# A change to a kernel

A Trainium2 kernel in raw Bass. Each change is traced through the code before it is run; then its result is given, and at the end why.

## The inputs

From the reference program:

~~~python
kernel_name = 'mk_xattn_ffn_d2_seqx_r8_87a907'
~~~

The reference program's inputs, by name, type and shape:

~~~text
x: float32 [16, 128, 128]
ctx_1024: float32 [16, 128, 128]
L0_xattn_Wq: float32 [128, 128]
L0_xattn_bq: float32 [128]
L0_xattn_Wk: float32 [128, 128]
L0_xattn_bk: float32 [128]
L0_xattn_Wv: float32 [128, 128]
L0_xattn_bv: float32 [128]
L0_xattn_Wo: float32 [128, 128]
L0_xattn_bo: float32 [128]
L0_ffn_gate_w: float32 [128, 8]
L0_ffn_gate_b: float32 [8]
L0_ffn_w1: float32 [8, 128, 512]
L0_ffn_b1: float32 [8, 512]
L0_ffn_w2: float32 [8, 512, 128]
L0_ffn_b2: float32 [8, 128]
L0_ffn_ws1: float32 [128, 512]
L0_ffn_bs1: float32 [512]
L0_ffn_ws2: float32 [512, 128]
L0_ffn_bs2: float32 [128]
L1_xattn_Wq: float32 [128, 1024]
L1_xattn_Wk: float32 [128, 1024]
L1_xattn_Wv: float32 [128, 1024]
L1_xattn_Wo: float32 [1024, 128]
L1_xattn_bo: float32 [128]
L1_ffn_Wg: float32 [8, 128]
L1_ffn_W1: float32 [8, 352, 128]
L1_ffn_W2: float32 [8, 352, 128]
L1_ffn_W3: float32 [8, 128, 352]
~~~

## The kernel

This version passes the check below. Parts that the changes do not touch are left out, as marked.

~~~python
from contextlib import ExitStack
import numpy as np
import concourse.bass as bass
from concourse import mybir
F32 = mybir.dt.float32
F32R = mybir.dt.float32r
U32 = mybir.dt.uint32
ALU = mybir.AluOpType
ACT = mybir.ActivationFunctionType
AX_X = mybir.AxisListType.X
B, S, D = 16, 128, 128
TOK = B * S
H = 16
HD0, HD1 = 8, 64
INNER1 = H * HD1
E = 8
HID0, HID1 = 512, 352
E0 = E + 1
EPS = 1e-5
GROUP = 512
NG = TOK // GROUP
BPG = GROUP // S
QUADS = H // 4
UNITS = QUADS * BPG
NU = NG * UNITS
AHEAD = 4
SLOTS = 6
SCALE0 = 1.0 / (D / H) ** 0.5
# ... lines 29 to 33 left out
WCOLS = max(WCOLS0, WCOLS1)
WCHUNK = WCOLS // 2
RING = 4
LAG = 3
def span(start, size):
    return slice(start, start + size) if isinstance(start, int) else bass.ds(start, size)
def until(eng, sem, value):
    if not isinstance(value, int) or value > 0:
        eng.wait_ge(sem, value)
def group(g):
    return slice(g * GROUP, (g + 1) * GROUP)
def tile(t):
    return slice(t * 128, (t + 1) * 128)
NORMS = [(2 * l + p, g) for l in range(2)
# ... lines 48 to 53 stand in the diff
              {"stats": 6, "power": 7, "scale": 8, "turn": 9, "copy": 10, "split": 11}]
def norm_at(l, n, stage):
    g, u = divmod(n, UNITS)
    at = []
# ... lines 58 to 91 left out
        self.psum, self.filled, self.read = psum, filled, read
        self.order = []
# ... lines 94 to 100 left out
def build(nc, a, out):
    gate_rows = nc.dram_tensor("gate_rows", [2, E, TOK], F32, kind="Internal").ap()
    with ExitStack() as ctx:
        def sb(name, shape, dt=F32, stack=ctx):
            return stack.enter_context(nc.sbuf_tensor(name, shape, dt))
        def sem(name):
            return ctx.enter_context(nc.semaphore(name))
        bank = [ctx.enter_context(nc.psum_tensor(f"bank{i}", [128, GROUP], F32)) for i in range(8)]
# ... lines 109 to 111 left out
        xt_hi, xt_lo = sb("xt_hi", [128, TOK], F32R), sb("xt_lo", [128, TOK], F32R)
# ... lines 113 to 116 left out
        zeros = sb("zeros", [128, WCHUNK])
# ... lines 118 to 134 left out
        w_hi = [sb(f"w_hi{i}", [128, WCOLS], F32R) for i in range(2)]
        w_lo = [sb(f"w_lo{i}", [128, WCOLS], F32R) for i in range(2)]
# ... lines 137 to 139 left out
        x_in, ct_in = [sem(f"x_in{g}") for g in range(NG)], [sem(f"ct_in{g}") for g in range(NG)]
        const_in, late_in, wo1_in = sem("const_in"), sem("late_in"), sem("wo1_in")
        dve, pool_own = sem("dve"), sem("pool_own")
        ct_split = sem("ct_split")
# ... lines 144 to 150 stand in the diff
        stored, finished = sem("stored"), sem("finished")
        dve_n = [0]
        def seq(ins):
            dve_n[0] += 1
            ins.then_inc(dve, 1)
            return dve_n[0]
        def norm_stats(v, phase, g):
# ... lines 158 to 160 left out
            elif phase == 2:
                v.wait_ge(bank7.read, bank7.done(("y", 0, g)))
            else:
                last = ("O", phase // 2, (g + 1) * BPG - 1)
                turns = layers[phase // 2][0].side_turns(*last[::2])
                v.wait_ge(turns.read, turns.done(last))
# ... lines 167 to 178 left out
        def norm_scale(v, phase, g):
            v.wait_ge(pow_done, NORM_NO[phase, g] + 1)
            for t in range(g * BPG, (g + 1) * BPG):
                ins = v.tensor_scalar(xn[:, tile(t)], x[:, tile(t)], meanvar[:, 2 * t:2 * t + 1],
                                      rstd[:, t:t + 1], ALU.subtract, ALU.mult)
            ins.then_inc(xn_ready, 1)
        def norm_turns(phase, g):
            return bank7 if (phase == 2 and g) or (phase == 3 and g < NG - 1) else bank6
        def norm_turn(pe, phase, g):
# ... lines 188 to 190 left out
            for b in range(BPG):
                ins = pe.transpose(turns.psum[:, tile(b)], xn[:, tile(g * BPG + b)], ident[:, :])
            ins.then_inc(turns.filled, 1)
        def norm_copy(act, phase, g):
            turns = norm_turns(phase, g)
            act.wait_ge(turns.filled, turns.upto(("norm", phase, g)))
            act.activation(xt[:, group(g)], turns.psum[:, :], ACT.Copy).then_inc(turns.read, 1)
        def norm_split(v, phase, g):
            turns = norm_turns(phase, g)
            v.wait_ge(turns.read, turns.done(("norm", phase, g)))
            k = seq(v.tensor_copy(xt_hi[:, group(g)], xt[:, group(g)]))
            v.wait_ge(dve, k)
            v.tensor_tensor(xt_lo[:, group(g)], xt[:, group(g)], xt_hi[:, group(g)].bitcast(F32),
                            ALU.subtract).then_inc(xt_ready, 1)
        def split_context(v, g):
            v.wait_ge(ct_in[g], 16)
            k = seq(v.tensor_copy(ct_hi[:, group(g)], ct[:, group(g)]))
            v.wait_ge(dve, k)
            v.tensor_tensor(ct_lo[:, group(g)], ct[:, group(g)], ct_hi[:, group(g)].bitcast(F32),
                            ALU.subtract).then_inc(ct_split, 1)
        def add_bias(p, phase, g):
            p.wait_ge(xn_ready, NORM_NO[phase, g] + 1)
            xv = x[:, group(g)].rearrange("p (b d) -> p b d", b=BPG)
            bb = bo[phase // 2][:, :].rearrange("p (o d) -> p o d", o=1).to_broadcast([128, BPG, D])
            p.tensor_tensor(xv, xv, bb, ALU.add).then_inc(bo_added, 1)
        def y_turn(pe, l, g):
            X = layers[l][1]
            pe.wait_ge(X.y_added, NG * (X.n - 2) + g + 1)
            until(pe, bank7.read, bank7.before(("y", l, g)))
            for b in range(BPG):
                ins = pe.transpose(bank[7][:, tile(b)], y[:, tile(g * BPG + b)], ident[:, :])
            ins.then_inc(bank7.filled, 1)
        def y_add(v, l, g):
            v.wait_ge(bank7.filled, bank7.upto(("y", l, g)))
            v.tensor_tensor(x[:, group(g)], bank[7][:, :], x[:, group(g)], ALU.add).then_inc(bank7.read, 1)
        def logits_tensor(pe, r):
            l, t0, nt = ROUTES[r]
            last = 2 * l + 1, (t0 + nt) // BPG - 1
            turns = norm_turns(*last)
            pe.wait_ge(turns.read, turns.done(("norm",) + last))
            until(pe, bank7.read, bank7.before(("logits", r)))
            for i in range(nt):
                ins = pe.matmul(bank[7][:, i * E:(i + 1) * E], xt[:, tile(t0 + i)], gw[l][:, :], start=True, stop=True)
            ins.then_inc(bank7.filled, 1)
        def rows_tensor(pe, r):
# ... lines 236 to 238 left out
            pe.transpose(bank[7][0:E * nt, 0:128], combine[:, 0:E * nt], ident[:, :]).then_inc(bank7.filled, 1)
        route_k = {}
        def route_vector(v, r, step):
# ... lines 242 to 249 left out
            if step == 1:
                v.wait_ge(bank7.read, bank7.done(("logits", r)))
            elif step:
                v.wait_ge(dve, route_k[0])
            if step == 0:
                v.wait_ge(bank7.filled, bank7.upto(("logits", r)))
                ps = bank[7][:, 0:nt * E].rearrange("p (t e) -> p t e", e=E)
                if l == 0:
                    bias = gb[:, :].rearrange("p (o e) -> p o e", o=1).to_broadcast([128, nt, E])
                    v.tensor_tensor(lg, ps, bias, ALU.add).then_inc(bank7.read, 1)
                else:
                    v.tensor_copy(lg, ps).then_inc(bank7.read, 1)
# ... lines 262 to 296 left out
        def rows_vector(v, r):
# ... lines 298 to 300 left out
            v.tensor_copy(combine_t[0:E * nt, :], bank[7][0:E * nt, 0:128]).then_inc(bank7.read, 1)
# ... lines 302 to 304 left out
        def route_sync(sp, r):
            l, t0, nt = ROUTES[r]
            sp.wait_ge(bank7.read, bank7.done(("rows", r)))
# ... lines 308 to 311 left out
        class Attention:
            def __init__(self, l, stack):
                self.l = l
                n = f"{l}"
                s = lambda name: sem(name + n)
                self.w_loaded = s("w_loaded")
                self.scored, self.maxed, self.exped = s("scored"), s("maxed"), s("exped")
# ... lines 319 to 321 left out
                self.cleared = s("cleared")
                self.keys_v, self.keys_p, self.keys_high = s("keys_v"), s("keys_p"), s("keys_high")
                b_ = lambda name, shape, dt=F32: sb(name + n, shape, dt, stack)
# ... lines 325 to 345 stand in the diff
                self.side_at = side_jobs(l)
                self.out_per = 4 if l == 0 else 2
            def early_sides(self, n):
                early = self.l == 0 or n % UNITS == 0 or len(self.side_at[n]) > 1
                return [job for job in self.side_at[n] if job[0] == "V" and early]
# ... lines 351 to 360 left out
            def side_turns(self, name, item):
                spare = name == "V" and item < BPG or name == "O" and item >= BPG * (NG - 1)
# ... lines 363 to 369 left out
        def three(pe, ps, w_hi, w_lo, m_hi, m_lo):
            pe.matmul(ps, w_lo, m_hi, start=True, stop=False)
            pe.matmul(ps, w_hi, m_lo, start=False, stop=False)
            return pe.matmul(ps, w_hi, m_hi, start=False, stop=True)
# ... lines 374 to 388 left out
        def keys_low(v, A, block, job):
            turns = A.qk_turns(block, job)
            v.wait_ge(A.keys_high, 4 * block + job + 1)
            v.tensor_tensor(by_batch(A.k_lo[block % 2], job), turns.psum[:, :].rearrange("p (b s) -> p b s", b=BPG),
                            by_batch(A.k_hi[block % 2], job).bitcast(F32), ALU.subtract).then_inc(turns.read, 1)
        def att_tensor(pe, A):
            l = A.l
            def qk_job(block, job):
# ... lines 397 to 404 left out
                else:
                    pe.wait_ge(bank6.read, bank6.done(("norm", 0, g)))
                pe.matmul(turns.psum[:, :], A.w[w][:, :], (xt if w == "q" else ct)[:, group(g)],
                          start=True, stop=True).then_inc(turns.filled, 1)
            def side_job(name, item):
# ... lines 410 to 412 left out
                if name == "V" and l == 0:
                    t = item
                    pe.wait_ge(ct_in[t // BPG], 16)
                    ins = pe.matmul(side_ps, ct[:, t * S:(t + 1) * S], A.w["v"][:, :], start=True, stop=True)
                elif name == "V":
# ... lines 418 to 420 left out
                    for k in range(2):
                        c = tile(g * BPG + b + k)
                        ins = three(pe, side_ps[:, k * 256:(k + 1) * 256], ct_hi[:, c], ct_lo[:, c], wv_hi[:, w], wv_lo[:, w])
                else:
                    g, b = divmod(item, BPG)
                    pe.wait_ge(A.out_copied, (g + 1) * UNITS // A.out_per - (1 if l and b < 2 else 0))
                    parts = QUADS if l == 0 else 8
                    for i in range(parts):
                        at = A.ot_slot(g, i) * GROUP
                        ins = pe.matmul(side_ps, A.ot[:, at + b * S:at + (b + 1) * S],
                                        A.wo[:, i * D:(i + 1) * D], start=(i == 0), stop=(i == parts - 1))
                ins.then_inc(turns.filled, 1)
            def score(n):
# ... lines 434 to 442 left out
                else:
                    turns = A.qk_turns(block, 3)
                    pe.wait_ge(turns.read, turns.done(("qk", l, block, 3)))
                    pe.wait_ge(xt_ready, SPLIT_NO[2, g] + 1)
                until(pe, A.exped, n - 1)
                keys = slice(b * 512, (b + 1) * 512)
                if l == 0:
                    ins = pe.matmul(ps[:, :], A.q[g % 2][:, tile(b)], A.k[block % 2][:, keys], start=True, stop=True)
                else:
                    t, k_hi, k_lo = tile(g * BPG + b), A.k_hi[block % 2], A.k_lo[block % 2]
                    ins = three(pe, ps[:, :], xt_hi[:, t], xt_lo[:, t], k_hi[:, keys], k_lo[:, keys])
                ins.then_inc(A.scored, 1)
            def turn(n):
                pe.wait_ge(A.normed, n + 1)
                if n < 2:
                    spare = (bank2, bank3)[n]
                    pe.wait_ge(spare.read, len(spare.order))
                if n > 1:
                    pe.wait_ge(*A.copied(n - 2))
                for j in range(4):
                    ins = pe.transpose(bank[2 + n % 2][:, j * 128:(j + 1) * 128],
                                       A.p[n % SLOTS][:, j * 128:(j + 1) * 128], ident[:, :])
                ins.then_inc(A.turned, 1)
            def weigh(n):
# ... lines 467 to 476 left out
                pe.wait_ge(turns.read, turns.done(("V", l, v_item)))
                pt = A.pt[n % 2]
                for j in range(4):
                    if l == 0:
                        at = (b * H + 4 * quad + j) * 32
                        ins = pe.matmul(ps[32 * j:32 * j + 32, b * 128:(b + 1) * 128], A.v[:, at:at + 32],
                                        pt[:, j * 128:(j + 1) * 128], start=True, stop=True)
                    else:
# ... lines 485 to 487 left out
                        ins = pe.matmul(ps[64 * half:64 * half + 64, col:col + 128],
                                        A.v[block % 2][:, at:at + 64],
                                        pt[:, j * 128:(j + 1) * 128], start=True, stop=True)
                ins.then_inc(A.weighed, 1)
            if l == 0:
                pe.wait_ge(A.w_loaded, 16 * A.n_loads)
            else:
                pe.wait_ge(wo1_in, 16)
                pe.wait_ge(aw_split, 2)
                pe.wait_ge(bank6.read, bank6.done(("head", H - 1)))
                pe.wait_ge(layers[0][1].hi_done, layers[0][1].per * E0)
# ... lines 499 to 516 left out
            if l:
                pe.wait_ge(layers[0][1].y_added, NG * (E0 - 1))
            for n in range(NU + 2):
                if n + 4 < NU:
                    score(n + 4)
                if n < NU:
                    turn(n)
                    for job in A.qk_at(n):
                        qk_job(*job)
# ... lines 526 to 531 stand in the diff
                    for job in A.late_sides(n):
                        side_job(*job)
                for item in norm_at(l, n, "turn"):
                    norm_turn(pe, *item)
# ... lines 536 to 544 left out
        def att_scalar(act, A):
            l = A.l
            def exps(n):
# ... lines 548 to 550 left out
                for j in range(4):
                    col = (n % SLOTS) * 4 + j
                    ins = act.activation(A.p[n % SLOTS][:, j * 128:(j + 1) * 128],
                                         bank[n % 2][:, j * 128:(j + 1) * 128], ACT.Exp,
                                         bias=negmax[:, col:col + 1], scale=1.0, accum_out=total[:, col:col + 1])
                ins.then_inc(A.exped, 1)
            def copy_out(n):
                act.wait_ge(A.turned, n + 1)
                until(act, A.weighed, n - 1)
                act.activation(A.pt[n % 2][:, :], bank[2 + n % 2][:, :], ACT.Copy).then_inc(A.turned_a, 1)
            def qk_copy(block, job):
# ... lines 562 to 564 left out
                g, turns, w = block // QUADS, A.qk_turns(block, job), "kq"[job]
                act.wait_ge(turns.filled, turns.upto(("qk", l, block, job)))
                out_, bias, scale = ((A.q, A.bq_scaled, SCALE0) if w == "q" else (A.all_k, A.bias["k"], 1.0))
                until(act, A.scored, UNITS * (g - 1))
# ... lines 569 to 579 stand in the diff
                    qk_copy(1, job)
                if job == 0:
                    exps(1)
            exps(2)
            for n in range(NU + 1):
# ... lines 585 to 587 left out
                if n + 3 < NU:
# ... lines 589 to 591 left out
                        qk_copy(*job)
                for item in norm_at(l, n, "copy"):
                    norm_copy(act, *item)
                if n and (l or (n - 1) % 2 == 0):
# ... lines 596 to 605 stand in the diff
                until(p, A.scored, BPG * (block - 1))
                kk = A.k[block % 2][:, :].rearrange("p (b h s) -> p b h s", b=BPG, h=4)[:, :, j, :]
                ins = p.tensor_tensor(kk, A.all_k[g % 2][:, :].rearrange("p (b s) -> p b s", b=BPG),
                                      masks[:, 4 * quad + j:4 * quad + j + 1].rearrange("p (b s) -> p b s", b=1)
                                      .to_broadcast([128, BPG, S]), ALU.mult)
                if j == 3:
                    ins.then_inc(A.keys_p, 1)
            if l == 0:
# ... lines 614 to 620 stand in the diff
                pr = A.p[n % SLOTS][:, :].rearrange("p (h s) -> p h s", h=4)
                p.tensor_tensor(pr, pr, rtotal[:, s:s + 4].rearrange("p (h o) -> p h o", o=1).to_broadcast([128, 4, 128]),
# ... lines 623 to 628 stand in the diff
                    add_bias(p, *item)
                if 8 <= n < 8 + 8 * 4 and n % 4 == 0:
                    e, piece = divmod((n - 8) // 4, 4)
                    split_weights(p, layers[l][1], e, e, piece // 2, piece % 2)
        def att_vector(v, A):
# ... lines 634 to 640 left out
            def invert(n):
                v.wait_ge(A.exped, n + 1)
# ... lines 643 to 645 left out
            def copy_out(n):
                v.wait_ge(A.turned, n + 1)
                until(v, A.weighed, n - 1)
                v.tensor_copy(A.pt[n % 2][:, :], bank[2 + n % 2][:, :]).then_inc(A.turned_v, 1)
            def out_copy(chunk):
# ... lines 651 to 657 left out
                if l == 0:
                    v.tensor_copy(A.ot[:, group(A.ot_slot(g, c))], ps[:, :]).then_inc(A.out_copied, 1)
# ... lines 660 to 664 left out
            def head_keys(block, j):
                g, quad = divmod(block, QUADS)
                v.wait_ge(bank6.read, bank6.done(("qk", 0, QUADS * g, 0)))
                until(v, A.scored, BPG * (block - 1))
                kk = A.k[block % 2][:, :].rearrange("p (b h s) -> p b h s", b=BPG, h=4)[:, :, j, :]
                ins = v.tensor_scalar(kk, A.all_k[g % 2][:, :].rearrange("p (b s) -> p b s", b=BPG),
                                      masks[:, 4 * quad + j:4 * quad + j + 1], None, ALU.mult)
                if j == 1:
                    ins.then_inc(A.keys_v, 1)
            def side(name, item):
# ... lines 675 to 677 left out
                if name == "V" and l == 0:
                    b = item % BPG
                    until(v, A.weighed, UNITS * (item // BPG) - BPG + b + 1 if item >= BPG else 0)
                    if item < BPG:
                        v.wait_ge(A.cleared, 1)
                    vv = A.v[:, b * 512:(b + 1) * 512].rearrange("p (h c) -> p h c", h=H)[:, :, 0:HD0]
                    v.tensor_tensor(vv, side_ps.rearrange("p (h c) -> p h c", h=H),
                                    A.bv[:, :].rearrange("p (h c) -> p h c", h=H), ALU.add).then_inc(turns.read, 1)
                elif name == "V":
                    block, b = divmod(item, BPG)
                    until(v, A.weighed, item + 1 - 8 + 1)
                    v.tensor_copy(A.v[block % 2][:, b * 256:(b + 2) * 256], side_ps).then_inc(turns.read, 1)
                else:
                    t = item
                    xs = x[:, t * D:(t + 1) * D]
                    v.wait_ge(bo_added, NG * l + t // BPG + 1)
                    v.tensor_tensor(xs, side_ps, xs, ALU.add).then_inc(turns.read, 1)
# ... lines 695 to 711 left out
            for n in range(NU + 3):
# ... lines 713 to 730 left out
                if "rows_copy" in steps:
                    rows_vector(v, r)
                if 0 in steps:
# ... lines 734 to 741 stand in the diff
                    if item[0]:
                        norm_split(v, *item)
                for item in norm_at(l, n, "stats"):
# ... lines 745 to 747 left out
                for step in steps:
                    if isinstance(step, int) and step:
                        route_vector(v, r, step)
            for job in A.side_at[NU]:
                side(*job)
        class Experts:
            def __init__(self, l, stack):
                self.l = l
                n = f"_x{l}"
                s = lambda name: sem(name + n)
# ... lines 758 to 763 stand in the diff
                self.at = {w: k * hid for k, w in enumerate(names)}
# ... lines 765 to 774 stand in the diff
                self.route = 0 if l == 0 else NG
                self.logits_at, self.rows_at = (5, 13) if l == 0 else (6, 10)
# ... lines 777 to 783 stand in the diff
                self.gate_part_in = [s(f"gate_part{g}_in") for g in range(NG)]
                self.h_ps, self.acted, self.multiplied = s("h_ps"), s("acted"), s("multiplied")
                self.hi_done, self.lo_done, self.h_used = s("hi_done"), s("lo_done"), s("h_used")
                self.y_added, self.y_read = s("y_added"), s("y_read")
            def heads_at(self, first, j):
                return {14 + 2 * i: i for i in range(H // 2)}.get(j) if first and self.l == 0 else None
            def keys_at(self, last, j):
                return {2: 0, 4: 1, 6: 2, 9: 3}.get(j) if last and self.l == 0 else None
            def w(self, halves, i, name, cols, rows=128):
                return halves[i][0:rows, self.at[name] + cols.start:self.at[name] + cols.stop]
# ... lines 794 to 809 left out
        def ffn_sync(sp, X):
            def body(pair, n):
                for i in range(n):
                    s = 2 * pair + i
                    load_weights(sp, X, s)
                    if X.l == 0:
                        sp.wait_ge(X.hi_done, X.per * (s - 1))
# ... lines 817 to 834 left out
        def split_weights(p, X, e, i, chunk, low):
            c = slice(chunk * X.cols // 2, (chunk + 1) * X.cols // 2)
            if not low:
# ... lines 838 to 840 left out
                p.tensor_tensor(w_hi[i][:, c], w_raw[:, c], zeros[:, 0:X.cols // 2], ALU.add).then_inc(X.rounded, 1)
                return
            p.wait_ge(X.rounded, 2 * e + chunk + 1)
            p.tensor_tensor(w_lo[i][:, c], w_raw[:, c], w_hi[i][:, c].bitcast(F32), ALU.subtract).then_inc(X.raw_split, 1)
        def ffn_pool(p, X):
# ... lines 846 to 855 left out
            body((X.n - 1) // 2, 2 - X.n % 2)
            if X.l == 0:
                p.wait_ge(aw_in, 48)
# ... lines 859 to 865 stand in the diff
        def head_weights_tensor(pe, X, i):
            pe.wait_ge(aw_in, 48)
            for k, turns in enumerate((bank7, bank6)):
                rows = slice(HD1 * k, HD1 * (k + 1))
                until(pe, turns.read, turns.before(("head", 2 * i + k)))
                pe.matmul(turns.psum[:, 0:D], X.aw_raw["k"][rows, tile(i)], X.aw_raw["q"][rows, tile(i)],
                          start=True, stop=True).then_inc(turns.filled, 1)
        def head_weights_vector(v, i):
            for k, turns in enumerate((bank7, bank6)):
                c = tile(2 * i + k)
                v.wait_ge(turns.filled, turns.upto(("head", 2 * i + k)))
                done = seq(v.tensor_scalar(wkq_hi[:, c], turns.psum[:, 0:D], SCALE1, None, ALU.mult))
                v.wait_ge(dve, done)
# ... lines 879 to 907 stand in the diff
                width = X.width(hb)
                unit = j // X.nb
                ps = bank[4 + unit % 2]
                if hb == 0:
                    until(pe, X.y_read, ubase + unit - 1)
                pe.wait_ge(X.hi_done, base + j + 1)
                pe.wait_ge(X.lo_done, base + j + 1)
                wc = slice(hb * 128, (hb + 1) * 128)
                hi, lo = X.w(w_hi, i, "out", wc, width), X.w(w_lo, i, "out", wc, width)
                hh, hl = X.h_hi[j % RING][0:width, :], X.h_lo[j % RING][0:width, :]
                pe.matmul(ps[:, :], lo, hh, start=(hb == 0), stop=False)
                pe.matmul(ps[:, :], hi, hl, start=False, stop=False)
                pe.matmul(ps[:, :], hi, hh, start=False, stop=(hb == X.nb - 1)).then_inc(X.h_used, 1)
            def body(pair, n):
                e0 = 2 * pair
# ... lines 923 to 929 stand in the diff
                        norm_turn(pe, 2 * X.l + 1, NG - 1)
                    if first and j == X.logits_at:
                        logits_tensor(pe, X.route)
                    if first and j == X.rows_at:
                        rows_tensor(pe, X.route)
                    if X.heads_at(first, j) is not None:
                        head_weights_tensor(pe, X, X.heads_at(first, j))
# ... lines 937 to 949 left out
        def ffn_scalar(act, X):
            def body(pair, n):
                e0 = 2 * pair
                base = X.per * e0
                first, last = isinstance(pair, int) and pair == 0, isinstance(pair, int) and pair > 0
                for j in range(n * X.per):
                    if first and j == 4:
# ... lines 957 to 964 stand in the diff
                    act.wait_ge(X.h_ps, base + j + 1)
                    if X.l == 0:
                        bias = b1[j // X.per][:, hb:hb + 1]
                        if j % X.per == 0:
                            act.wait_ge(X.bias_in[j // X.per], pair * 16 + 16)
                        until(act, X.lo_done, base + j - 3)
                        act.activation(X.h[r][:, :], bank[r][:, :], ACT.Gelu, bias=bias).then_inc(X.acted, 1)
                        until(act, X.h_used, base + j - 3)
                        act.activation(X.h_hi[r][:, :], bank[r][:, :], ACT.Gelu, bias=bias).then_inc(X.hi_done, 1)
                        continue
                    until(act, X.multiplied, base + j - 3)
                    act.activation(X.act[r][0:width, :], bank[2 * (j % 2)][0:width, :], ACT.Silu).then_inc(X.acted, 1)
                    if not (isinstance(e0, int) and e0 == 0 and j == 0):
                        high(base, j - 1)
            def high(base, j):
                width, r = X.width(j % X.nb), j % RING
                act.wait_ge(X.multiplied, base + j + 1)
# ... lines 982 to 988 stand in the diff
            def low(base, j):
                width, r = X.width(j % X.nb), j % RING
                v.wait_ge(X.hi_done, base + j + 1)
                until(v, X.h_used, base + j - 3)
                v.tensor_tensor(X.h_lo[r][0:width, :], X.h[r][0:width, :], X.h_hi[r][0:width, :].bitcast(F32),
                                ALU.subtract).then_inc(X.lo_done, 1)
            def gather(p, j):
                e0, base, ubase = 2 * p, 2 * X.per * p, 2 * NG * p
                unit = j // X.nb
                tg = unit % NG
# ... lines 999 to 1001 left out
                v.wait_ge(X.h_used, base + j + 1)
                ps = bank[4 + unit % 2]
                if isinstance(e, int) and e == 0:
                    if X.l == 0:
                        v.tensor_scalar(y[:, m], ps[:, :], b2[:, 0:1], None, ALU.add).then_inc(X.y_read, 1)
                    else:
                        v.wait_ge(X.gate_part_in[tg], 16)
                        v.tensor_tensor(y[:, m], ps[:, :], X.gate[0][:, m], ALU.mult).then_inc(X.y_read, 1)
                    return
                if X.l == 0 and isinstance(e, int) and e == 1:
                    v.wait_ge(X.gate_part_in[tg], 16)
# ... lines 1013 to 1016 left out
                if X.l == 0:
                    v.scalar_tensor_tensor(out=X.weighted[:, :], in0=ps[:, :], scalar=b2[:, span(e, 1)], in1=gate,
                                           op0=ALU.add, op1=ALU.mult).then_inc(X.y_read, 1)
                else:
                    v.tensor_tensor(X.weighted[:, :], ps[:, :], gate, ALU.mult).then_inc(X.y_read, 1)
                v.wait_ge(X.y_read, ubase + unit + 1)
                v.tensor_tensor(y[:, m], y[:, m], X.weighted[:, :], ALU.add).then_inc(X.y_added, 1)
            def body(p, n):
                base = 2 * X.per * p
                zero, last = isinstance(p, int) and p == 0, isinstance(p, int) and p > 0
                for j in range(n * X.per):
# ... lines 1028 to 1037 left out
                        head_weights_vector(v, X.heads_at(zero, j - 1))
                    if X.keys_at(last, j - 1) is not None:
                        keys_low(v, layers[1][0], 0, X.keys_at(last, j - 1))
                    if last and j - 1 in X.turn_at:
# ... lines 1042 to 1051 stand in the diff
                        width, r = X.width(j % X.nb), j % RING
                        v.wait_ge(X.acted, base + j + 1)
                        until(v, X.hi_done, base + j - 3)
                        v.tensor_tensor(X.h[r][0:width, :], bank[2 * (j % 2) + 1][0:width, :], X.act[r][0:width, :],
                                        ALU.mult).then_inc(X.multiplied, 1)
                        if not (zero and j == 0):
                            low(base, j - 1)
                    done = j - LAG - 1
                    if (done + 1) % X.nb == 0 and not (zero and done < 0):
                        gather(p, done)
            X.loop(v, body)
            tail = X.n - 1 if X.n % 2 else X.n - 2
# ... lines 1064 to 1069 stand in the diff
            if X.l:
                for g in range(len(X.turn_at), NG):
                    y_add(v, 1, g)
        layers = []
# ... lines 1074 to 1079 left out
        A0 = layers[0][0]
        A0.loads = [(A0.w["k"][:, :], a["wk0"]), (A0.w["q"][:, :], a["wq0"]), (A0.bias["k"][:, :], a["bk"]),
                    (A0.bias["q"][:, :], a["bq"]), (A0.w["v"][:, :], a["wv0"]), (A0.bv[:, :], a["bv"].to_broadcast([128, D])), (A0.wo[:, :], a["wo0"])]
        A0.n_loads = len(A0.loads)
        constants = [(masks, "masks"), (ident, "ident"), (minus_half, "minus_half")]
        late = [(euler, "euler"), (expert_no, "expert_no"), (gw[0], "gw0"), (gw[1], "gw1"), (b2, "b2")]
        N_LATE = len(late) + 3
        block = ctx.enter_context(nc.Block())
        @block.tensor
        def _(pe):
            pe.wait_ge(const_in, 16 * len(constants))
            norm_turn(pe, 0, 0)
            for l, (A, X) in enumerate(layers):
                att_tensor(pe, A)
                if l == 0:
                    pe.wait_ge(late_in, 16 * N_LATE)
                ffn_tensor(pe, X)
        @block.sync
        def _(sp):
# ... lines 1099 to 1106 left out
            for dst, src in A0.loads[:2]:
                sp.dma_start(dst, src).then_inc(A0.w_loaded, 16)
            for dst, name in constants:
                sp.dma_start(dst[:, :], a[name]).then_inc(const_in, 16)
            for dst, src in A0.loads[2:]:
                sp.dma_start(dst, src).then_inc(A0.w_loaded, 16)
            for dst, name in late:
                sp.dma_start(dst[:, :], a[name]).then_inc(late_in, 16)
            sp.dma_start(gb[:, :], a["gb"].to_broadcast([128, E])).then_inc(late_in, 16)
            for l in range(2):
                sp.dma_start(bo[l][:, :], a[f"bo{l}"].to_broadcast([128, D])).then_inc(late_in, 16)
# ... lines 1118 to 1120 left out
            for l, (A, X) in enumerate(layers):
                if l:
                    sp.wait_ge(layers[0][1].raw_split, 2 * E0)
                load_weights(sp, X, 0)
                load_weights(sp, X, 1)
                if l == 0:
                    for i in range(2):
                        sp.dma_start(b1[i][:, :], a["b1"][i * 128:(i + 1) * 128]).then_inc(X.bias_in[i], 16)
# ... lines 1129 to 1135 stand in the diff
                t = slice(g * BPG, (g + 1) * BPG)
                sp.dma_start(out[t].rearrange("b s d -> s b d"), x[:, group(g)].rearrange("s (b d) -> s b d", b=BPG)
                             ).then_inc(finished, 16)
            sp.wait_ge(finished, 16 * NG)
        @block.scalar
        def _(act):
            norm_copy(act, 0, 0)
            for A, X in layers:
                att_scalar(act, A)
# ... lines 1145 to 1155 stand in the diff
        @block.vector
        def _(v):
# ... lines 1158 to 1164 stand in the diff
                if l == 0:
                    v.wait_ge(late_in, 16 * N_LATE)
                ffn_vector(v, X)
# ... lines 1168 to 1219 left out
~~~

## The check

Each version is built for the chip and then run in the instruction-level simulator with its race detector on. The run must end, and the outputs must be finite and agree with the reference within bounds. A version can fail by a data race, a semaphore race, a deadlock, NaN or inf, wrong values, a read of memory that it has not written, or a refusal by the build. The simulator fills memory that was never written with NaN and refuses most reads of bytes that still belong to an earlier tile. The race detector takes semaphore waits and drains, with what follows from them, as order. Queue order serves between TensorE's matmuls and transposes, except in the row-tile case below; on another engine it does not order a compute instruction's write after an earlier compute instruction's read, whatever the distance. It also counts as data races, when nothing orders them, two engines on one PSUM bank and 32-partition quadrant, reads included; two matmuls from different row tiles of one tiling mode into one bank and quadrant; and two Pool instructions in which different Q7 cores both read or both write the same 16 partitions, the cores being counted from each operand's start partition. A wait on an engine's compute instruction covers its earlier compute instructions. Most reads of SBUF or PSUM bytes last written under another tensor's name are refused, padding included.

## Change 1, to the kernel above

~~~diff
--- before.py
+++ after.py
@@ -48,6 +48,7 @@
          for p, g in ((0, 0), (0, 1), (0, 2), (1, 0), (0, 3), (1, 1), (1, 2), (1, 3))]
 NORM_NO = {item: n for n, item in enumerate(NORMS)}
 SPLIT_NO = {item: n for n, item in enumerate(item for item in NORMS if item[0])}
+CONTEXT_STEPS = [15, 31, 47, 48]
 OWN_STEPS = [{"stats": 0, "power": 1, "scale": 2, "turn": 3, "copy": 4, "bias": 4, "split": 5},
              {"y_turn": 0, "y_add": 1, "stats": 4, "power": 5, "scale": 6, "turn": 7, "copy": 8, "bias": 8, "split": 9}]
 NEXT_STEPS = [{"stats": 8, "power": 9, "scale": 10, "turn": 11, "copy": 12, "split": 13},
@@ -144,7 +145,7 @@
         norm_in, pow_done, xn_ready = sem("norm_in"), sem("pow_done"), sem("xn_ready")
         xt_ready = sem("xt_ready")
         bank2, bank3, bank6, bank7 = [Turns(bank[i], sem(f"bank{i}_filled"), sem(f"bank{i}_read")) for i in (2, 3, 6, 7)]
-        bo_added = sem("bo_added")
+        bo_added, bias_scaled = sem("bo_added"), sem("bias_scaled")
         aw_in, aw_split = sem("aw_in"), sem("aw_split")
         route_diff, route_exp = sem("route_diff"), sem("route_exp")
         combined = sem("combined")
@@ -325,21 +326,22 @@
                 self.p = [b_(f"p{i}_", [128, 512]) for i in range(SLOTS)]
                 self.pt = [b_(f"pt{i}_", [128, 512]) for i in range(2)]
                 if l == 0:
+                    self.k = [b_(f"k{i}_", [128, BPG * 4 * S]) for i in range(2)]
                     self.w = {w: b_("w" + w, [128, D]) for w in "kqv"}
                     self.wo = b_("wo", [128, QUADS * D])
                     self.bias = {w: b_("b" + w, [128, 1]) for w in "qk"}
                     self.bq_scaled, self.bv = b_("bq_scaled", [128, 1]), b_("bv", [128, D])
                     self.q = [b_(f"q{i}_", [128, GROUP]) for i in range(2)]
                     self.all_k = [b_(f"all_k{i}_", [128, GROUP]) for i in range(2)]
-                    self.k = [b_(f"k{i}_", [128, BPG * 4 * S]) for i in range(2)]
                     self.v = b_("v", [128, BPG * H * 32])
                     self.ot = b_("ot", [128, (QUADS + 1) * GROUP])
                 else:
                     self.wo = wo1
-                    self.v = [b_(f"v{i}_", [128, BPG * 256]) for i in range(2)]
-                    self.ot = b_("ot", [128, 8 * GROUP])
                     self.k_hi, self.k_lo = [None] * 2, [None] * 2
                     for i in (1, 0):
+                        if i == 0:
+                            self.v = [b_(f"v{i}_", [128, BPG * 256]) for i in range(2)]
+                            self.ot = b_("ot", [128, 8 * GROUP])
                         self.k_hi[i] = b_(f"k_hi{i}_", [128, BPG * 4 * S], F32R)
                         self.k_lo[i] = b_(f"k_lo{i}_", [128, BPG * 4 * S], F32R)
                 self.qk_jobs = 2 if l == 0 else 4
@@ -526,6 +528,9 @@
                 if n < NU:
                     for job in A.early_sides(n):
                         side_job(*job)
+                if NU <= n < NU + layers[l][1].early:
+                    pe.wait_ge(A.exped, NU)
+                    hidden(pe, layers[l][1], 0, 0, n - NU, 0)
                 if n >= 2:
                     weigh(n - 2)
                 if n < NU:
@@ -569,11 +574,9 @@
                 act.activation(out_[g % 2][:, :], turns.psum[:, :], ACT.Identity, bias=bias[:, :],
                                scale=scale).then_inc(turns.read, 1)
             if l == 0:
-                act.wait_ge(A.cleared, 2)
+                act.wait_ge(bias_scaled, 1)
                 for job in range(2):
                     qk_copy(0, job)
-            else:
-                act.wait_ge(layers[0][1].y_added, NG * (E0 - 1))
             exps(0)
             for job in range(4):
                 if l:
@@ -596,10 +599,6 @@
                     copy_out(n - 1)
         def att_pool(p, A):
             l = A.l
-            if l == 0:
-                p.memset(A.v[:, :], 0.0).then_inc(A.cleared, 1)
-            else:
-                add_bias(p, 2, 0)
             def head_keys(block, j):
                 g, quad = divmod(block, QUADS)
                 p.wait_ge(bank6.read, bank6.done(("qk", 0, QUADS * g, 0)))
@@ -614,7 +613,6 @@
                 for block in range(2):
                     for j in (2, 3):
                         head_keys(block, j)
-                add_bias(p, 0, 0)
             for n in range(NU):
                 s = (n % SLOTS) * 4
                 p.wait_ge(A.inverted, n + 1)
@@ -623,6 +621,10 @@
                                 ALU.mult).then_inc(A.normed, 1)
                 if l == 0 and n % 4 >= 2 and n // 4 + 2 < QUADS * NG:
                     head_keys(n // 4 + 2, n % 4)
+                if n == 4:
+                    if l == 0:
+                        p.wait_ge(late_in, 16 * N_LATE)
+                    add_bias(p, 2 * l, 0)
                 for item in norm_at(l, n, "power"):
                     norm_power(p, *item)
                 for item in norm_at(l, n, "bias"):
@@ -734,8 +736,8 @@
                     route_vector(v, r, 0)
                 if l == 0 and n % 4 in (1, 2) and n // 4 + 2 < QUADS * NG:
                     head_keys(n // 4 + 2, n % 4 - 1)
-                if l == 0 and n < NU and n % UNITS == UNITS - 1:
-                    split_context(v, n // UNITS)
+                if l == 0 and n in CONTEXT_STEPS:
+                    split_context(v, CONTEXT_STEPS.index(n))
                 if n > 2 and (n - 2) % A.out_per == 0:
                     out_copy((n - 2) // A.out_per - 1)
                 for item in norm_at(l, n, "split"):
@@ -758,6 +760,7 @@
                 self.n = E0 if l == 0 else E
                 self.nb = JOBS0 if l == 0 else JOBS1
                 self.per = self.nb * NG
+                self.early = 2 - l
                 hid = HID0 if l == 0 else HID1
                 self.width = lambda hb: min(128, hid - 128 * hb)
                 names = ("in", "out") if l == 0 else ("in", "up", "out")
@@ -765,10 +768,10 @@
                 self.cols = (len(names) - 1) * hid + self.nb * 128
                 b_ = lambda name, shape, dt=F32: sb(name + n, shape, dt, stack)
                 self.gate = [b_(f"gate{i}_", [128, TOK]) for i in range(2)]
+                self.act = [b_(f"act{i}_", [128, GROUP]) for i in range(RING)] if l else None
                 self.h = [b_(f"h{i}_", [128, GROUP]) for i in range(RING)]
                 self.h_hi = [b_(f"hh{i}_", [128, GROUP], F32R) for i in range(RING)]
                 self.h_lo = [b_(f"hl{i}_", [128, GROUP], F32R) for i in range(RING)]
-                self.act = [b_(f"act{i}_", [128, GROUP]) for i in range(RING)] if l else None
                 if l == 0:
                     self.aw_raw = {w: b_("aw_raw_" + w, [128, INNER1]) for w in "vqk"}
                 self.bias_in = [s("bias_in_a"), s("bias_in_b")]
@@ -777,7 +780,7 @@
                 self.steps_at = ({6: (0,), 7: (1,), 8: (2,), 9: (3,), 11: (4, 5), 12: (6, 7)} if l == 0 else
                                  {7: (0, 1, 2), 8: (3, 4, 5), 9: (6, 7)})
                 last = self.per if l else 0
-                self.turn_at = [last + self.nb * (g + 1) + LAG + 1 for g in range(1 if l == 0 else 2)]
+                self.turn_at = [last + self.nb * (g + 1) + LAG + (3, 2)[l] for g in range(1 if l == 0 else 2)]
                 self.weighted = b_("weighted", [128, GROUP])
                 self.w_in, self.rounded, self.raw_split = s("w_in"), s("rounded"), s("raw_split")
                 self.gate_in = [s("gate_in_a"), s("gate_in_b")]
@@ -859,7 +862,7 @@
                 for i in range(2):
                     c = slice(512 * i, 512 * (i + 1))
                     p.tensor_tensor(wv_hi[:, c], X.aw_raw["v"][:, c], zeros[:, 0:512], ALU.add).then_inc(pool_own, 1)
-                    p.wait_ge(pool_own, i + 2)
+                    p.wait_ge(pool_own, i + 1)
                     p.tensor_tensor(wv_lo[:, c], X.aw_raw["v"][:, c], wv_hi[:, c].bitcast(F32),
                                     ALU.subtract).then_inc(aw_split, 1)
                 norm_power(p, 2, 0)
@@ -879,29 +882,29 @@
                 v.scalar_tensor_tensor(out=wkq_lo[:, c], in0=turns.psum[:, 0:D], scalar=SCALE1,
                                        in1=wkq_hi[:, c].bitcast(F32), op0=ALU.mult, op1=ALU.subtract
                                        ).then_inc(turns.read, 1)
+        def hidden(pe, X, e, i, j, base):
+            tg, hb = divmod(j % X.per, X.nb)
+            width = X.width(hb)
+            m = slice(tg * GROUP, (tg + 1) * GROUP)
+            c = slice(hb * 128, hb * 128 + width)
+            if j % X.per == 0:
+                pe.wait_ge(X.raw_split, 2 * e + 2)
+            if isinstance(e, int) and e == 0 and j == 2 - X.l:
+                for spare in (bank2, bank3):
+                    pe.wait_ge(spare.read, len(spare.order))
+            if isinstance(e, int) and e == 0 and hb == 0:
+                pe.wait_ge(xt_ready, SPLIT_NO[2 * X.l + 1, tg] + 1)
+            if X.l == 0:
+                until(pe, X.hi_done, base + j - 3)
+                three(pe, bank[j % 4][0:width, :], X.w(w_hi, i, "in", c), X.w(w_lo, i, "in", c),
+                      xt_hi[:, m], xt_lo[:, m]).then_inc(X.h_ps, 1)
+            else:
+                until(pe, X.multiplied, base + j - 1)
+                for k, w in enumerate(("in", "up")):
+                    ins = three(pe, bank[2 * (j % 2) + k][0:width, :], X.w(w_hi, i, w, c), X.w(w_lo, i, w, c),
+                                xt_hi[:, m], xt_lo[:, m])
+                ins.then_inc(X.h_ps, 1)
         def ffn_tensor(pe, X):
-            def hidden(e, i, j, base):
-                tg, hb = divmod(j % X.per, X.nb)
-                width = X.width(hb)
-                m = slice(tg * GROUP, (tg + 1) * GROUP)
-                c = slice(hb * 128, hb * 128 + width)
-                if j % X.per == 0:
-                    pe.wait_ge(X.raw_split, 2 * e + 2)
-                if isinstance(e, int) and e == 0 and j == 2 - X.l:
-                    for spare in (bank2, bank3):
-                        pe.wait_ge(spare.read, len(spare.order))
-                if isinstance(e, int) and e == 0 and hb == 0:
-                    pe.wait_ge(xt_ready, SPLIT_NO[2 * X.l + 1, tg] + 1)
-                if X.l == 0:
-                    until(pe, X.hi_done, base + j - 3)
-                    three(pe, bank[j % 4][0:width, :], X.w(w_hi, i, "in", c), X.w(w_lo, i, "in", c),
-                          xt_hi[:, m], xt_lo[:, m]).then_inc(X.h_ps, 1)
-                else:
-                    until(pe, X.multiplied, base + j - 1)
-                    for k, w in enumerate(("in", "up")):
-                        ins = three(pe, bank[2 * (j % 2) + k][0:width, :], X.w(w_hi, i, w, c), X.w(w_lo, i, w, c),
-                                    xt_hi[:, m], xt_lo[:, m])
-                    ins.then_inc(X.h_ps, 1)
             def outward(j, base, ubase):
                 i = (j // X.per) % 2
                 tg, hb = divmod(j % X.per, X.nb)
@@ -923,7 +926,8 @@
                 base, ubase = X.per * e0, NG * e0
                 first, last = isinstance(pair, int) and pair == 0, isinstance(pair, int) and pair > 0
                 for j in range(n * X.per):
-                    hidden(e0 + j // X.per, j // X.per, j, base)
+                    if not (first and j < X.early):
+                        hidden(pe, X, e0 + j // X.per, j // X.per, j, base)
                     if not (first and j < LAG):
                         outward(j - LAG, base, ubase)
                     if first and j == 3:
@@ -957,8 +961,6 @@
                         norm_copy(act, 2 * X.l + 1, NG - 1)
                     if X.keys_at(last, j - 1) is not None:
                         keys_high(act, layers[1][0], 0, X.keys_at(last, j - 1))
-                    if X.l == 0 and last and j == X.turn_at[0] + 6:
-                        norm_copy(act, 2, 0)
                     e, hb = e0 + j // X.per, j % X.nb
                     width = X.width(hb)
                     r = j % RING
@@ -982,7 +984,9 @@
                 until(act, X.h_used, base + j - 3)
                 act.activation(X.h_hi[r][0:width, :], X.h[r][0:width, :], ACT.Copy).then_inc(X.hi_done, 1)
             X.loop(act, body)
-            if X.l:
+            if X.l == 0:
+                norm_copy(act, 2, 0)
+            else:
                 high(0, X.per * X.n - 1)
         def ffn_vector(v, X):
             norm_stats(v, 2 * X.l + 1, NG - 1)
@@ -1042,10 +1046,8 @@
                         y_add(v, X.l, X.turn_at.index(j - 1))
                     if last and X.l == 0 and j == X.turn_at[0] + 1:
                         norm_stats(v, 2, 0)
-                    if last and X.l == 0 and j == X.turn_at[0] + 4:
+                    if last and X.l == 0 and j == X.turn_at[0] + 3:
                         norm_scale(v, 2, 0)
-                    if last and X.l == 0 and j == X.turn_at[0] + 7:
-                        norm_split(v, 2, 0)
                     if X.l == 0:
                         low(base, j)
                     else:
@@ -1064,6 +1066,8 @@
             rest = X.per * (X.n - tail)
             if X.l:
                 low(X.per * tail, rest - 1)
+            else:
+                norm_split(v, 2, 0)
             for done in range(rest - LAG - 1, rest):
                 if (done + 1) % X.nb == 0:
                     gather(tail // 2, done)
@@ -1129,7 +1133,7 @@
                 else:
                     for r in range(1, NG):
                         route_sync(sp, r)
-                sp.wait_ge(X.h_ps, 1)
+                sp.wait_ge(X.h_ps, X.early + 1)
                 ffn_sync(sp, X)
             for g in range(NG):
                 sp.wait_ge(bank7.read, bank7.done(("y", 1, g)))
@@ -1145,11 +1149,11 @@
                 ffn_scalar(act, X)
         @block.gpsimd
         def _(p):
-            p.memset(zeros[:, :], 0.0).then_inc(pool_own, 1)
+            p.memset(zeros[:, :], 0.0)
+            p.memset(A0.v[:, :], 0.0).then_inc(A0.cleared, 1)
             p.wait_ge(const_in, 16 * len(constants))
             norm_power(p, 0, 0)
-            p.wait_ge(late_in, 16 * N_LATE)
-            p.wait_ge(pool_own, 1)
+            p.wait_ge(A0.cleared, 1)
             for A, X in layers:
                 att_pool(p, A)
                 ffn_pool(p, X)
@@ -1158,7 +1162,7 @@
             norm_stats(v, 0, 0)
             norm_scale(v, 0, 0)
             v.wait_ge(A0.w_loaded, 16 * A0.n_loads)
-            v.tensor_scalar(A0.bq_scaled[:, :], A0.bias["q"][:, :], SCALE0, None, ALU.mult).then_inc(A0.cleared, 1)
+            v.tensor_scalar(A0.bq_scaled[:, :], A0.bias["q"][:, :], SCALE0, None, ALU.mult).then_inc(bias_scaled, 1)
             v.wait_ge(const_in, 16 * len(constants))
             for l, (A, X) in enumerate(layers):
                 att_vector(v, A)
~~~

### Trace

1. Hunks in order.
- `CONTEXT_STEPS = [15, 31, 47, 48]`: new vector steps for `split_context`.
- `bias_scaled`: new semaphore.
- `Attention` buffers: in layer 0 `k` moves to just after `pt`. In layer 1 `k_hi[1]`, `k_lo[1]` come before `v`, `ot`, `k_hi[0]`, `k_lo[0]`.
- `att_tensor`: `hidden(...)` runs at n = NU.. for `X.early` jobs (banks 0 and 1).
- `att_scalar`: waits `bias_scaled`. The layer 1 wait on `y_added` is gone.
- `att_pool`: the memset moves out, and `add_bias(p, 2 * l, 0)` moves to n == 4.
- `att_vector`: split steps.
- `Experts`: `early = 2 - l`, `act` moves before `h`, and `turn_at` uses `LAG + (3, 2)[l]`.
- `ffn_pool`: the wait becomes `pool_own, i + 1`.
- `hidden` is hoisted, and its first jobs are skipped in `ffn_tensor`.
- `norm_copy(act, 2, 0)` and `norm_split(v, 2, 0)` move after the loops, and `norm_scale` moves to turn_at + 3.
- Sync waits `h_ps` ≥ `early + 1`.
- The gpsimd and vector preambles use `cleared` and `bias_scaled`.

2. Context split. NG = 4, UNITS = 16, NU = 64. The old steps were 15, 31, 47, 63 and the new ones are 15, 31, 47, 48, so `CONTEXT_STEPS.index(n)` gives 0..3 in order. Each still waits `ct_in[g]`. `ct_hi` and `ct_lo` are written once per group. Closed.

3. Preamble. The memset of `zeros` has no increment now, but the memset of `A0.v` after it increments `cleared`, and Pool waits `cleared` ≥ 1. A wait on an engine's compute instruction covers its earlier compute instructions, so `zeros` is ready for `split_weights`. `pool_own` then counts only the `wv_hi` writes, 1 and 2, and the waits are i + 1 = 1 and 2. `cleared` now has one source. Act reads `bq_scaled` after `bias_scaled` ≥ 1. Closed.

4. `add_bias` at n = 4. In layer 0 `late_in` is waited first, so `bo` is loaded. `add_bias` waits `xn_ready`, so the reads by `norm_scale` are past. The reader is side "O", which waits `bo_added` ≥ NG * l + t // BPG + 1, and its group 0 items need 16 units of output (`out_copied`). Pool at n = 4 depends on none of those. Closed.

5. Early hidden, PSUM. Layer 0: j = 0, 1 write banks 0, 1. Layer 1: j = 0 writes banks 0 and 1. Readers there are the exps and the maxima before them, and `pe.wait_ge(A.exped, NU)` precedes. Banks 2 and 3 are first written at j = 2 - l, which is never an early job, so the `spare` wait stays with it. `xt_ready` for group 0 of phases 1 and 3 is produced many units before n = 64. `raw_split` ≥ 2 comes from Pool at n = 8..20. No cycle.

6. Early hidden, SBUF aliasing. Does Act write `X.h[0]` while PE still reads attention data, now that `h_ps` = 1 no longer follows `weigh(63)`? With both stacks at one base, as the reordering implies, layer 0 attention has `p` 0..12288, `pt` ..16384, `k` ..32768. Experts 0 has `gate` 0..16384, `h` ..24576, `h_hi` ..32768, `h_lo` ..40960. `h` and `h_hi` fall exactly on `k`, last read by `score(63)`, issued at n = 59 before the early job. `h_lo` is written by Vector, which first runs `norm_stats(v, 1, NG - 1)`, behind the last "O" job. Gate DMAs wait `h_ps` ≥ 3, after `weigh(63)` and its read of `pt`. Closed for layer 0.

7. Layer 1. Attention has `k_hi[1]` 16384..24576, `k_lo[1]` ..32768, `v` ..40960, `ot` ..57344, `k_hi[0]` from 57344. Experts 1 has `act` 16384..24576, `h` ..32768, `h_hi` ..40960, `h_lo` ..49152. `act[0]` lands on dead `k_hi[1]`. `h_hi[0]`, over `v`, is written only after `multiplied` ≥ 1, which Vector signals after its attention work. Gate waits for `h_ps` ≥ 2, job 1. Closed.

8. Removed `y_added` wait in `att_scalar`. `exps(3)` writes `p[3]`, bytes 6144..8192, which alias group 3 of `gate[0]`, and the last gather reads that after `norm_split`. `exps` uses `negmax`, a Vector product, and Vector's program has every gather before `att_vector`. The wait for `negmax` is in left-out lines, but `maxed` exists for it and the exponent needs it. Such a wait covers the gathers. No finding from printed lines.

9. Layer 0 `turn_at`. nb = 4 and `turn_at[0]` = 0 + 4 + 3 + 3 = 10. The tail body has n = 1, so j = 0..15. Vector: `y_add` at j = 11, stats at 11, scale at 13, then `norm_split` after the loop. The Act copy is after its loop, too. PE's `norm_turn` for (2, 0) stands in left-out lines, so whether its step still fires is not decided here.

10. Layer 1 `turn_at`. HID1 = 352 and `width = min(128, hid - 128 * hb)` give three jobs, 128, 128 and 96, so nb = 3 and per = 12. `last = self.per` = 12.
- g = 0: 12 + 3 + 3 + 2 = 20 (was 19).
- g = 1: 12 + 6 + 3 + 2 = 23 (was 22).
X.n = 8 is even, so the last body has n = 2 and `for j in range(n * X.per)` runs j = 0..23.

11. Does Vector still perform both adds? The line is `if last and j - 1 in X.turn_at:` followed by `y_add(v, X.l, X.turn_at.index(j - 1))`. j - 1 reaches 22 at most. At j = 21, j - 1 = 20 and `y_add(v, 1, 0)` runs. For 23, j would have to be 24, which the loop never reaches. Formerly 22 was met at j = 23.

12. Does the tail catch it? After the loop, `for g in range(len(X.turn_at), NG): y_add(v, 1, g)` starts at len = 2, so only g = 2 and 3 run. `y_add(v, 1, 1)` is never issued, and with it one `then_inc(bank7.read, 1)` is lost.

13. Consequence. If PE issues `y_turn(1, 1)`, its turn for ("y", 1, 2) waits `bank7.read` up to `bank7.before(("y", 1, 2))`, which counts the missing read. Vector's `y_add(v, 1, 2)` waits `bank7.filled` at that turn's count. Neither moves. Sync also waits `bank7.read` ≥ `bank7.done(("y", 1, g))` for every g, and the total is one short. No schedule supplies it.

14. Weighing. The new aliasing and early jobs close. The certain fault is the missing layer 1 add for group 1: Vector, PE and Sync should end waiting on `bank7` counts that never come. The layer 0 `norm_turn` step is unseen and would also lead to a hang. The forecast is a deadlock near the kernel's end.

Verdict before the run: it deadlocks (chance of passing: 4 in 100).

### Result

The version deadlocked.

~~~text
DeadlockException: Deadlock detected!
simulate(): machine quiescent with 15 timeline(s) still parked — deadlock:
  Core 0: DVE waits for PE, PE waits for DVE.
  The program has branches, so an instruction said to be still to come may never run.
  Core 0: DVE is stuck at I-11500 (TensorTensor, kernel.py:226): bank7_filled (Sem124) is 103 and must be >= 104. PE I-5272 (Matmult, kernel.py:222) would add 1, but comes 3 instructions after I-5269, where PE is stuck; 1 more instruction would add to it.
  Core 0: PE is stuck at I-5269 (Matmult, kernel.py:222): bank7_read (Sem125) is 102 and must be >= 103. DVE I-11500 (TensorTensor, kernel.py:226) would add 1, but DVE is stuck at it; 1 more instruction would add to it.
  Core 0: ACT is stuck at I-11509 (EventSemaphore, just after kernel.py:985): barrier_Pool_Activation_
~~~

## Trying a fix

Steps 11 to 13 found it. DVE at I-11500 has `bank7_filled` 103 and needs 104; PE at I-5269 has `bank7_read` 102 and needs 103. PE turned group 1, but `y_add(v, 1, 1)` was never issued. The tail must add group 1 first, which keeps the later turns; restoring the offset would discard them.

~~~diff
--- before.py
+++ after.py
@@ -1073,5 +1073,5 @@
                     gather(tail // 2, done)
             if X.l:
-                for g in range(len(X.turn_at), NG):
+                for g in range(len(X.turn_at) - 1, NG):
                     y_add(v, 1, g)
         layers = []
~~~

The loop still adds group 0 at j = 21, and the tail now adds groups 1, 2 and 3 once each, in the order of PE's turns. The remaining gathers precede these adds and need only PE's outward matmuls, likely issued before PE's turn for group 2, so no new cycle appears. All `bank7.read` counts are supplied. The remaining risk is a race or wrong value that the deadlock hid; the aliasing traced so far closes, so passing is likely. Chance of passing: 88 in 100.

The patched version passed the check.

The run confirms that the add for group 1 was the only fault this check met; the patched version was not run on a chip. It cures the fault by issuing the lost add and keeps the later layer 1 turns. Group 1's add now comes after the last gathers. The lines that place PE's turns for groups 1 to 3 are left out; that PE turned group 1 and had groups 2 and 3 still to come is read from the message's counts. `len(X.turn_at) - 1` holds only while exactly the last entry falls on the loop's last j; no other printed place needs mending.

## Why change 1 failed

The deciding rule is loop arithmetic in the code: a consumer that acts one trip late, under `j - 1 in X.turn_at`, can serve an entry of at most 22 when the last trip is j = 23. Before the change the second entry was 22, met at j = 23, and the tail rightly began at g = 2. A chip would hang too, because no instruction that can still run raises either semaphore; not run on a chip.

The trace in hindsight. The forecast was right. Steps 10 to 12 decided it. Two side remarks do not hold. Step 14 says that the unseen layer 0 `norm_turn` step "would also lead to a hang"; the run got past it. Step 4's "16 units" is too many for layer 1's first two "O" items, which wait for `UNITS // A.out_per - 1` = 7 copies, 14 units; its conclusion stands. Step 13 left open whether PE issues the group 1 turn, and the counts settle it: PE did issue the group 1 turn and stopped at the next one. Step 9's doubt about the unseen layer 0 `norm_turn` is settled, since the run reached layer 1's `y_add` calls after the loop, and the patched version keeps the 3 for layer 0. Step 8 rested on left-out lines for the wait before `negmax`; the patched version keeps that edit, so the checker accepts it. The aliasing of steps 6 and 7 also stands in the patched version.

To carry over. When a step table for a software-pipelined loop is shifted, compare its largest entry plus each consumer's lag (`j - 1 in X.turn_at`) with the last trip, and check where the tail loop picks up.
